# A change to a kernel

A Trainium2 kernel in Tile. Each change is traced through the code before it is run; then its result is given, and at the end why.

## The inputs

From the reference program:

~~~python
kernel_name = 'mk_conv_attn_hybrid_d4_conv_nchw96_1eb0de'
~~~

The reference program's inputs, by name, type and shape:

~~~text
x: float32 [4, 96, 64, 64]
L0_conv_in_norm_g: float32 [96]
L0_conv_in_norm_b: float32 [96]
L0_conv_in_proj_w: float32 [384, 96]
L0_conv_conv_w: float32 [192, 1, 3, 3]
L0_conv_conv_b: float32 [192]
L0_conv_x_proj_w: float32 [4, 38, 192]
L0_conv_dt_w: float32 [4, 192, 6]
L0_conv_dt_b: float32 [4, 192]
L0_conv_A_logs: float32 [768, 16]
L0_conv_Ds: float32 [768]
L0_conv_out_norm_g: float32 [192]
L0_conv_out_norm_b: float32 [192]
L0_conv_out_proj_w: float32 [96, 192]
L1_conv_weight: float32 [96, 96, 3, 3]
L1_conv_bias: float32 [96]
L1_conv_offset_w: float32 [18, 96, 3, 3]
L1_conv_offset_b: float32 [18]
L1_conv_mask_w: float32 [9, 96, 3, 3]
L1_conv_mask_b: float32 [9]
L2_attn_w1: float32 [192, 96]
L2_attn_bn1_gamma: float32 [192]
L2_attn_bn1_beta: float32 [192]
L2_attn_bn1_mean: float32 [192]
L2_attn_bn1_var: float32 [192]
L2_attn_r: float32 [192, 192]
L2_attn_i: float32 [192, 192]
L2_attn_rb: float32 [192]
L2_attn_ib: float32 [192]
L2_attn_w2: float32 [96, 192]
L2_attn_bn2_gamma: float32 [96]
L2_attn_bn2_beta: float32 [96]
L2_attn_bn2_mean: float32 [96]
L2_attn_bn2_var: float32 [96]
L2_ffn_W1: float32 [384, 96]
L2_ffn_b1: float32 [384]
L2_ffn_W2: float32 [96, 384]
L2_ffn_b2: float32 [96]
L3_attn_Wqkv: float32 [96, 288]
L3_attn_bqkv: float32 [288]
L3_attn_Wff: float32 [96, 96]
L3_attn_bff: float32 [96]
L3_ffn_W1: float32 [384, 96]
L3_ffn_b1: float32 [384]
L3_ffn_W2: float32 [96, 384]
L3_ffn_b2: float32 [96]
~~~

## The kernel

This version passes the check below. Parts that the changes do not touch are left out, as marked.

~~~python
from contextlib import ExitStack
import numpy as np
import concourse.bass as bass
import concourse.tile as tile
from concourse import mybir
F32 = mybir.dt.float32
F16 = mybir.dt.float16
BF16 = mybir.dt.bfloat16
F8 = mybir.dt.float8e5
I32 = mybir.dt.int32
U32 = mybir.dt.uint32
AF = mybir.ActivationFunctionType
# ... lines 13 to 15 left out
B, C, H, W = 4, 96, 64, 64
L = H * W
DI, NS, R, KG = 192, 16, 6, 4
D2 = DI - 128
T = 1024
NT = L // T
CH = 512
NCH = L // CH
NR = CH // W
PW = W + 2
# ... lines 26 to 33 left out
def prepare(x, **w):
# ... lines 35 to 73 left out
    dtw = np.concatenate([w["L0_conv_dt_w"], w["L0_conv_dt_b"][:, :, None]], axis=2)
# ... lines 75 to 110 left out
    cen = (np.eye(DI) - 1.0 / DI).astype(f)
# ... lines 112 to 119 left out
    yy, xx = np.divmod(np.arange(L).reshape(32, 128).T, W)
    ki, kj = np.divmod(np.arange(9), 3)
# ... lines 122 to 137 left out
class Step:
    def __init__(self, work, wait=0.0, holds=0, new=False, takes="", frees=""):
        self.work, self.wait, self.holds, self.new = work, wait, holds, new
        self.takes, self.frees = takes.split(), frees.split()
def cost(pe=0.0, dve=0.0, act=0.0, pool=0.0, **more):
    return Step((pe, dve, act, pool), **more)
def wait(us=0.0, **more):
    return Step((0.0,) * 4, us, **more)
NOTHING = wait()
BLOCKED = object()
PE, DVE, ACT, POOL = range(4)
# ... lines 149 to 152 left out
class Clock:
    def __init__(self):
        self.ends = [0.0] * 4
        self.own = 0.0
# ... lines 157 to 159 left out
    def now(self):
        return max(self.ends[DVE], self.due) if self.own is None else self.own
    def unit(self, scanned):
        self.due += PACE
        self.idle, self.beside = max(scanned, self.due), 0.0
    def has_room(self, work, ready):
        now = self.now()
        idle = self.idle if self.own is None else self.own
        if self.own is None and work[DVE] and self.beside >= BESIDE:
            return False
        first = next((e for e in (PE, ACT, DVE, POOL) if work[e]), None)
        if ready > (now if first is None else max(self.ends[first], idle)):
            return False
        return all(not w or e <= now + a for w, e, a in zip(work, self.ends, AHEAD))
    def precede(self, work):
        if self.enter and work[DVE] and self.own is None and self.entered + MARGIN <= self.ends[DVE]:
            self.enter()
    def add(self, engine, us, ready):
        self.ends[engine] = max(self.ends[engine], ready) + us
        return self.ends[engine]
    def queue(self, step, ready):
        end = ready
        for engine in (PE, ACT):
            if step.work[engine]:
                end = self.add(engine, step.work[engine], end)
        ends = [end]
        for engine in (DVE, POOL):
            if step.work[engine]:
                ends.append(self.add(engine, step.work[engine], end))
        self.beside += step.work[DVE]
        return max(ends) + step.wait
class Chain:
    def __init__(self, steps, ready):
# ... lines 193 to 199 stand in the diff
    while True:
        if more and len(active) < width:
            steps = next(chains, None)
            if steps is None:
                more = False
            else:
                active.append(Chain(steps, clock.now()))
                continue
        if not active:
            break
# ... lines 210 to 216 stand in the diff
            if clock.has_room(known.get((chain.kind, chain.done), (1.0,) * 4), chain.ready):
                break
        else:
            yield BLOCKED
            continue
        for tag in chain.takes:
            free[tag] -= 1
        clock.precede(known.get((chain.kind, chain.done), (0.0,) * 4))
        step = next(chain.steps, None)
        if step is None:
            net.hold(-chain.holds)
            active.remove(chain)
            end = max(end, chain.ready)
            continue
        for tag in step.frees:
            free[tag] += 1
        known[chain.kind, chain.done] = step.work
        chain.ready = clock.queue(step, chain.ready)
        chain.done += 1
        net.hold(step.holds - chain.holds)
        chain.holds, chain.new, chain.takes = step.holds, step.new, step.takes
        yield None
    yield wait(max(0.0, end - clock.now()))
class Stream:
    def __init__(self, net, work):
        self.net, self.work, self.ready, self.over, self.piped = net, work, 0.0, False, False
        self.held = 0
    def step(self):
        net = self.net
        net.stream = self
# ... lines 247 to 251 left out
        if step is False:
            self.over = True
            return False
        self.piped = step is None or step is BLOCKED
        if isinstance(step, Step):
            self.ready = net.clock.queue(step, net.clock.now())
        return step is not BLOCKED
class Net:
    def __init__(self, ctx, tc, ins):
        self.tc, self.nc, self.ins = tc, tc.nc, ins
        nc = self.nc
        self.const = ctx.enter_context(tc.tile_pool(name="const", bufs=1))
        self.dram = ctx.enter_context(tc.tile_pool(name="scratch", bufs=1, space=DRAM))
        self.psum = ctx.enter_context(tc.tile_pool(name="mm", bufs=3, space=PSUM))
        for name in ("vecs", "ident", "cen96", "grp3", "add4"):
            setattr(self, name, self.load(name, self.const))
        self.to_row = {}
        for n in (C, DI):
# ... lines 270 to 276 left out
        self.exp_and_log()
# ... lines 278 to 281 left out
    def load(self, name, pool, tag=None):
        src = self.ins[name]
        t = pool.tile(list(src.shape), F32, name="w_" + name, tag=tag or "w_" + name)
        self.nc.sync.dma_start(t, src)
        return t
    def vec(self, col, n=128, p0=0):
        return self.vecs[p0 : p0 + n, col : col + 1]
    def mm(self, name, p=128):
        own = self.own_banks and self.stream is self.streams[0]
        return (self.own_banks if own else self.psum).tile([128, CH], F32, name=name, tag="mm")[:p]
    def has_bank(self):
        if self.own_banks:
            return self.stream.held < (5 if self.stream is self.streams[0] else 3)
# ... lines 295 to 297 left out
    def exp_and_log(self):
        self.nc.scalar.preload_act_table_set("natural_log_exp_and_others")
    def in_program_order(self):
        last = {}
        why = mybir.DependencyInfo(mybir.DependencyClass.NoSync, mybir.DependencyReason.DATA)
        for ins in list(self.nc.cur_bb.bb.instructions):
            if not ins.is_executable:
                continue
            if ins.engine in last:
                self.tc.add_manual_dep(ins, last[ins.engine], why, reason="program order")
            last[ins.engine] = ins.name
    def inv_sqrt_steps(self, out, var, tmp, p):
        nc, eps = self.nc, self.eps[:p]
        nc.scalar.activation(out, var, AF.Ln, bias=eps)
        nc.scalar.activation(out, out, AF.Exp, scale=-0.5)
        nc.scalar.activation(tmp, out, AF.Square)
        yield cost(act=1.9)
# ... lines 315 to 317 left out
        yield cost(dve=2.2)
    def inv_sqrt(self, out, var, tmp, p):
        for _ in self.inv_sqrt_steps(out, var, tmp, p):
# ... lines 321 to 330 left out
        yield cost(dve=0.4)
# ... lines 332 to 334 left out
        yield cost(pe=0.3)
# ... lines 336 to 341 left out
        yield cost(dve=1.6)
# ... lines 343 to 345 left out
        yield cost(pe=0.3)
# ... lines 347 to 349 left out
    def centred(self, x, cen, dst, key, pool, bias=None):
        nc = self.nc
        var = self.mm(f"lnv{key}")
        self.hold(1)
        sqs = {}
        def chain(j):
            yield wait(new=True, takes="sq")
            cs = slice(j * CH, (j + 1) * CH)
            pc = self.mm(f"lnc{key}_{j}")
            nc.tensor.matmul(pc, lhsT=cen, rhs=x[:, cs], start=True, stop=True)
            pc = pc[:C]
            sq = sqs[j] = pool.tile([C, CH], F32, name=f"lnq{key}_{j}", tag="lnq", bufs=4)
            d, view = dst(j)
            if bias is None:
                nc.scalar.activation(sq, pc, AF.Square)
                nc.scalar.copy(d, view(pc))
            else:
                nc.scalar.activation(sq, pc, AF.Square, bias=bias)
                nc.scalar.activation(d, view(pc), AF.Identity, bias=bias)
            yield cost(pe=1.1, act=1.2, frees=f"v{j // 4}")
        def sums(r):
            yield wait(takes=f"v{r}")
# ... lines 372 to 379 left out
            yield cost(pe=1.3, frees="sq sq sq sq")
        def chains():
            for r in range(2):
                for q in range(4):
                    yield chain(4 * r + q)
                yield sums(r)
        yield from pipe(self, chains(), 5, every=-99, sq=4, v0=-3, v1=-3)
# ... lines 387 to 390 left out
    def spread(self, rstd, j, n, key):
        pb = self.mm(f"lnb{key}_{j}")
# ... lines 393 to 397 left out
class Unit:
    def __init__(self, b, k, step, g, i, q):
# ... lines 400 to 407 left out
        self.ts = slice(self.j * T, (self.j + 1) * T)
        self.bc = self.du = None
    def along(self, t):
        return t[:, ::-1] if self.back else t
class Layer0:
    def __init__(self, ctx, net, x1):
        self.net, self.x1 = net, x1
        tc, nc, ins = net.tc, net.nc, net.ins
        wp = ctx.enter_context(tc.tile_pool(name="l0w", bufs=1))
        for name in ("fold", "al", "ds"):
            setattr(self, name, net.load(name, wp))
# ... lines 419 to 425 left out
        self.wc_d = net.dram.tile([C, 9, 256], F32, name="wc_d")
        self.rep = wp.tile([128, 4, 128], BF16, name="rep16")
        self.minus = wp.tile([128, 128], BF16, name="minus")
        nc.vector.tensor_scalar_mul(self.minus, net.ident, -1.0)
        with tc.tile_pool(name="l0prep", bufs=1) as tp:
            nc.vector.tensor_copy(self.rep, net.load("rep", tp))
            w_in = net.load("w_in", tp)
            cw = tp.tile([C, 9, 256], F32, name="cwr")
            nc.sync.dma_start(cw, ins["cw"].partition_broadcast(C))
            nc.vector.tensor_mul(cw, cw, w_in[:, :256].unsqueeze(1).to_broadcast([C, 9, 256]))
            nc.sync.dma_start(self.wc_d, cw)
        dram = net.dram
        self.u_d = [dram.tile([DI, L], F32, name=f"u{b}") for b in range(B)]
        self.z_d = [dram.tile([DI, L], F32, name=f"z{b}") for b in range(B)]
        self.de_d = [dram.tile([KG, DI, L], F32, name=f"de{b}") for b in range(B)]
        self.du_d = [dram.tile([KG, 3, DI, L], BF16, name=f"du{b}") for b in range(B)]
        self.bc_d = [dram.tile([KG, 2 * NS, L], F32, name=f"bcd{b}") for b in range(B)]
        self.y_d = [dram.tile([KG, DI, L], F32, name=f"y{b}") for b in range(B)]
        self.sp = ctx.enter_context(tc.tile_pool(name="l0s", bufs=2))
        self.banks = ctx.enter_context(ExitStack())
        self.ps = self.banks.enter_context(tc.tile_pool(name="l0q", bufs=1, space=PSUM))
# ... lines 447 to 452 stand in the diff
        with tc.tile_pool(name=f"l0u{b}", bufs=1) as up:
            us = []
            yield from self.inputs(b, up, us)
            with tc.tile_pool(name=f"l0b{b}", bufs=1) as sm:
                xp_a, xp_c = (net.load(q, sm) for q in ("xp_a", "xp_c"))
                dtw = net.load("dtw", sm)
# ... lines 459 to 488 stand in the diff
                nc.gpsimd.memset(edge, 0.0)
            yield wait(4.0)
            stats = []
            yield from net.group_norm_stats(x, sm, f"0_{b}", stats)
            mean, rstd = stats
            cen = sm.tile([C, 128], F32, name=f"cen{b}", tag="cen", bufs=1)
            nc.vector.tensor_scalar_mul(cen, net.cen96, rstd)
            yield cost(dve=0.3)
            net.hold(1)
            pb = net.mm(f"cb{b}")
            nc.tensor.matmul(pb[:, 0:1], lhsT=cen, rhs=mean, start=True, stop=True)
            bias = sm.tile([C, 1], F32, name=f"cenb{b}", tag="cenb", bufs=1)
            nc.scalar.mul(bias, pb[:C, 0:1], -1.0)
            net.hold(-1)
            yield cost(pe=0.3, act=0.3)
            yield from net.centred(x, cen, lambda j: (rows(pad, j), as_rows), f"0_{b}", sm, bias)
            rs = net.rstd
            def chain(j):
                pb = net.spread(rs, 32 * (j % 4) + j // 4, C, f"0_{b}")
                yield cost(pe=1.2, holds=1)
                r = rows(pad, j)
                nc.vector.tensor_mul(r, r, as_rows(pb))
                yield cost(dve=0.7)
# ... lines 512 to 575 stand in the diff
            px = net.mm(f"px{b}_{q}_{j}")
            nc.tensor.matmul(px, lhsT=xp_a[:, q, :], rhs=ua, start=True, stop=False)
            yield cost(pe=1.3, holds=1)
# ... lines 579 to 586 stand in the diff
    def steps(self, b, ks, j, us, dtw, sm, xdbl):
        net = self.net
        nc = net.nc
        cs = slice(j * CH, (j + 1) * CH)
        tk = f"{b}_{j}_" + "".join(str(k) for k in ks)
        both = len(ks) == 2
        def tile_of(name, bufs):
# ... lines 594 to 603 stand in the diff
        lw, w1 = tile_of("lw", 1), tile_of("w1", 1)
        nc.scalar.activation(lw, ex, AF.Ln, bias=net.one)
        nc.scalar.activation(w1, ex, AF.Identity, bias=net.one)
        yield cost(pe=2.2 if both else 1.1, act=2.7, holds=1, takes="rl")
        rl = tile_of("rl", 2)
        nc.vector.scalar_tensor_tensor(w1, w1, -1.0, ex, ALU.add, ALU.subtract)
        yield cost(dve=0.7, holds=1)
        nc.gpsimd.tensor_sub(lw, lw, w1)
# ... lines 612 to 618 stand in the diff
                us[1][:, j * NR : (j + 1) * NR, :],
            )
        else:
            nc.vector.tensor_mul(ex, rl, us[2 if both else 0][:, cs])
        parts = ((0, 64, ks[0], 128), (64, 128, ks[1], 128)) if both else ((0, 128, ks[0], 0),)
        for p0, p1, k, c0 in parts:
            nc.sync.dma_start(self.de_d[b][k][c0 : c0 + p1 - p0, cs], rl[p0:p1])
        yield cost(dve=0.7, takes="du", frees="rl")
        du = sm.tile([128, 3, CH], BF16, name=f"du{tk}", tag="du", bufs=2)
        nc.scalar.copy(du[:, 0, :], ex)
        yield cost(act=0.6, new=True)
        pr = net.mm(f"pr{tk}")
        nc.tensor.matmul(pr, lhsT=net.ident, rhs=ex, start=True, stop=False)
        nc.tensor.matmul(pr, lhsT=self.minus, rhs=du[:, 0, :], start=False, stop=True)
        nc.scalar.copy(du[:, 1, :], pr)
        yield cost(pe=1.5, act=0.6, holds=1, frees="ex")
        nc.tensor.matmul(
            pr, lhsT=self.minus, rhs=du[:, 1, :], start=False, stop=True, skip_group_check=True
        )
        nc.scalar.copy(du[:, 2, :], pr)
        yield cost(pe=0.4, act=0.6)
        for p0, p1, k, c0 in parts:
            dst = self.du_d[b][k][:, c0 : c0 + p1 - p0, cs]
            nc.sync.dma_start(dst.rearrange("s c t -> c s t"), du[p0:p1])
        self.ready.update((b, k, both, j) for k in ks)
        yield wait(frees="du")
    def scan(self):
# ... lines 646 to 652 stand in the diff
            for q in range(2)
        ]
        ahead = 5
        loaded = 0
        clock = self.net.clock
        def at(m):
            return units[m] if 0 <= m < len(units) else None
        def made(u):
            return all(
                (u.b, u.k, both, 2 * u.j + h) in self.ready for both in (False, True) for h in range(2)
            )
        for n in range(len(units) + 7):
            for m in range(loaded, min(n + ahead + 1, len(units))):
                while not made(units[m]):
                    yield False
            if n == 0:
                while loaded < ahead:
                    self.fetch(units[loaded], units[loaded - 1] if loaded else None)
                    loaded += 1
                self.decay(at(0))
                self.decay(at(1))
# ... lines 674 to 676 left out
            for period, tick, load in ((24, 12, self.fetch_step), (8, 2, self.fetch_block)):
                u = at(n - n % period + period)
                if n % period == tick and u is not None and made(u):
                    load(u)
            for stage, m in ((self.inflow, n + 1), (self.decay, n + 2)):
                if at(m) is not None:
                    stage(at(m))
            if n % 2 == 1 and at(n - 5) is not None:
# ... lines 685 to 688 left out
            if at(n) is not None:
                self.recur(at(n), at(n - 6).summed if n >= 6 else 0.0)
            if at(n - 2) is not None:
                self.weigh(at(n - 2))
            if n % 2 == 0 and at(n - 6) is not None and at(n - 6).i == 3:
                self.settle(at(n - 6))
            if n % 2 == 1 and at(n - 7) is not None and at(n - 7).i == 3:
                self.store(at(n - 7))
            clock.unit(self.scanned[1])
            self.next = at(n + 1)
            if self.next is not None:
# ... lines 700 to 703 left out
    def fetch(self, u, before):
        sp, nc = self.sp, self.net.nc
        b, k, j, g, ts = u.b, u.k, u.j, u.g, u.ts
        c0 = 64 * g
        halves = [slice(j * T + h * CH, j * T + (h + 1) * CH) for h in range(2)]
        if not u.first_of_step:
            u.bc = before.bc
        elif u.bc is None:
            self.fetch_step(u)
        if u.first_of_step and u.step == 0:
            u.state = sp.tile([128, DI // D8], F32, name=f"st{u.key}", tag="st")
        else:
            u.state = before.state
        if not u.first_of_block:
            u.du, u.sums = before.du, before.sums
        else:
            u.sums = {"add": None}
            if u.du is None:
                self.fetch_block(u)
        if u.i == 1 and u.s == 1 and (k == 0 or u.back):
            add = u.sums["add"] = sp.tile([128, CH], F32, name=f"ad{u.key}", tag="ad", bufs=1)
            src = self.y_d[b][k - 2] if u.back else self.u_d[b]
            for h in range(2):
                nc.scalar.dma_start(add[64 * h : 64 * h + 64], src[c0 : c0 + 64, halves[h]])
        self.net.clock.add(ACT, 0.6, self.scanned[1])
        u.da = sp.tile([128, T], F32, name=f"da{u.key}", tag="da", bufs=6)
        src = self.de_d[b][k][c0 + D8 * u.s : c0 + D8 * u.s + D8, ts]
# ... lines 731 to 736 left out
    def fetch_block(self, u):
        u.du = []
        for q in range(2):
            t = self.sp.tile([96, T], BF16, name=f"du{u.key}_{q}", tag=f"du{q}")
            c0 = 64 * u.g + 32 * q
            self.net.nc.sync.dma_start(t, self.du_d[u.b][u.k][:, c0 : c0 + 32, u.ts])
            u.du.append(t)
    def decay(self, u):
        u.decayed = self.net.clock.add(ACT, 1.15, 0.0)
        a = u.k * (DI // D8) + u.n
        self.net.nc.scalar.activation(u.da, u.da, AF.Exp, scale=self.al[:, a : a + 1])
    def inflow(self, u):
        u.spread = self.net.clock.add(PE, 0.8, self.scanned[1])
# ... lines 750 to 764 left out
    def recur(self, u, free):
        nc, clock = self.net.nc, self.net.clock
        self.scanned = (self.scanned[1], clock.add(DVE, 2.33, max(u.decayed, free)))
        u.hh = self.sp.tile([128, T], F32, name=f"hh{u.key}", tag="hh", bufs=6)
        first = 0.0 if u.step == 0 else u.state[:, u.n : u.n + 1]
# ... lines 770 to 778 left out
    def total(self, u, v):
# ... lines 780 to 782 left out
        if u.i == 0:
            py = u.sums["py"] = self.ps.tile([128, CH], F32, name=f"py{u.key}", tag="py")
            if u.sums["add"] is not None:
                m = self.net.ident if u.back else self.skip[:, u.g, :]
                for q in range(4):
                    qs = slice(32 * q, 32 * q + 32)
                    nc.tensor.matmul(py[qs], lhsT=m[:, qs], rhs=u.sums["add"], start=True, stop=False)
        py = u.sums["py"]
# ... lines 791 to 804 left out
    def store(self, u):
        yb = u.sums["yb"]
        c0 = 64 * u.g
# ... lines 808 to 812 left out
    def behind(self, b):
        net = self.net
        tc, nc, ins = net.tc, net.nc, net.ins
        HB = 2
        while not all((b, 3, j) in self.summed for j in range(NT)):
            yield BLOCKED
        with (
            tc.tile_pool(name=f"l0o{b}", bufs=1, side="right") as big,
            tc.tile_pool(name=f"l0c{b}", bufs=2, side="right") as op,
        ):
            cen_a, cen_c, wo_a, wo_c = (net.load(q, big) for q in ("cen_a", "cen_c", "wo_a", "wo_c"))
            for j0 in range(NCH - HB, -1, -HB):
                if j0 % (NCH // 2) == NCH // 2 - HB:
# ... lines 826 to 832 left out
                    yield wait(4.0)
# ... lines 834 to 840 left out
                def centred(i):
                    j = j0 + i
                    cs = slice(j * CH, (j + 1) * CH)
# ... lines 844 to 848 left out
                    yield wait(5.0)
# ... lines 850 to 853 left out
                    for g, (o, c0, n) in enumerate(((ca, 0, 128), (cc, 128, D2))):
                        pc = net.mm(f"pc{g}{b}_{j}")
# ... lines 856 to 859 left out
                        pc = pc[:n]
# ... lines 861 to 877 left out
                def gated(i):
                    j = j0 + i
                    cs = slice(j * CH, (j + 1) * CH)
# ... lines 881 to 909 left out
class Layer1:
    def __init__(self, ctx, net, x1, x2):
        self.net, self.x1, self.x2 = net, x1, x2
# ... lines 913 to 915 left out
    def cleared(self):
        tc, nc = self.net.tc, self.net.nc
        with tc.tile_pool(name="l1z", bufs=1, side="right") as zp:
# ... lines 919 to 921 left out
            for v in self.views:
                for lo in (0, GW - 2):
                    nc.sync.dma_start(v[lo : lo + 2].rearrange("y x d -> x y d"), zero)
                    yield wait(6.0)
                    nc.sync.dma_start(v[:, lo : lo + 2], zero)
                    yield wait(6.0)
    def image(self, b):
        tc = self.net.tc
        with tc.tile_pool(name=f"l1i{b}", bufs=1, side="right") as ix:
# ... lines 931 to 936 left out
    def before(self, b, idx, wt):
        net = self.net
        tc, nc = net.tc, net.nc
        with tc.tile_pool(name=f"l1o{b}", bufs=1, side="right") as keep:
            om = keep.tile([128, 32, 27], F32, name=f"om{b}", tag="om")
            yield from self.offsets(b, om)
            yield from self.positions(b, om, idx, wt)
    def offsets(self, b, om):
        net = self.net
        tc, nc = net.tc, net.nc
        with tc.tile_pool(name=f"l1a{b}", bufs=1, side="right") as pre:
# ... lines 948 to 950 left out
            pad = pre.tile([C, PW, PW], F32, name=f"pad1_{b}", tag="pad")
            for edge in (pad[:, 0, :], pad[:, PW - 1, :], pad[:, :, 0], pad[:, :, PW - 1]):
                nc.gpsimd.memset(edge, 0.0)
            yield wait(4.0)
# ... lines 955 to 960 left out
            def filled(j):
                cs = slice(j * CH, (j + 1) * CH)
# ... lines 963 to 971 left out
            def chunk(j):
                r0 = j * NR
                po = net.mm(f"po{b}_{j}")
                for k in range(9):
                    dy, dx = divmod(k, 3)
# ... lines 977 to 1003 left out
                for q in range(4):
                    dy, dx = divmod(q, 2)
# ... lines 1006 to 1009 left out
                yield wait(frees="pix")
            yield from pipe(self.net, (chunk(j) for j in range(NCH)), 3, oc=1, pix=2)
    def positions(self, b, om, idx, wt):
        net = self.net
        tc, nc = net.tc, net.nc
        with tc.tile_pool(name=f"l1p{b}", bufs=1, side="right") as pre:
            base = net.load("base", pre)
            yield wait(4.0)
# ... lines 1018 to 1056 left out
    def sample(self, b, idx, wt):
        net = self.net
        tc, nc = net.tc, net.nc
        with tc.tile_pool(name=f"l1g{b}", bufs=1, side="right") as gp:
# ... lines 1061 to 1063 left out
            def taps(t, k0):
                yield wait(takes="g")
                key = f"{b}_{t}_{k0}"
                j, q = divmod(t, 2)
                cs = slice(j * 256, (j + 1) * 256)
                g = gp.tile([128, 3, 4 * C], F32, name=f"g{key}", tag="g", bufs=6)
                for k in range(3):
# ... lines 1071 to 1077 left out
                    yield cost(pool=1.5, wait=7.0 * (k == 2))
# ... lines 1079 to 1086 left out
                if added:
                    weights = wt[:, 9 * t + k0 : 9 * t + k0 + 3, :].unsqueeze(3).to_broadcast([128, 3, 4, C])
# ... lines 1089 to 1092 left out
                first = q == 0 and k0 == 0
# ... lines 1094 to 1125 left out
                yield wait(frees="xo")
            chains = (taps(t, k0) for t in range(4 * NCH) for k0 in (0, 3, 6))
            yield from pipe(self.net, chains, 8, g=6, st=1, xo=1)
class Fourier:
    def __init__(self, ctx, net):
        tc, nc, ins = net.tc, net.nc, net.ins
        self.net = net
        wp = ctx.enter_context(tc.tile_pool(name="l2w", bufs=1))
# ... lines 1134 to 1139 left out
        self.rows = wp.tile([128, DI], F32, name="rows")
# ... lines 1141 to 1145 left out
    def prepare(self, tp):
        net = self.net
        nc, ins = net.nc, net.ins
# ... lines 1149 to 1154 left out
        yield wait(6.0)
# ... lines 1156 to 1164 left out
        yield cost(dve=1.6)
# ... lines 1166 to 1171 left out
        yield cost(dve=1.6)
    def one_matrix(self, d, matrix, key):
        nc = self.net.nc
        def chain(c0):
            pt = self.net.mm(f"f{key}_{c0}").rearrange("p (c j) -> p c j", j=64)
            for c in range(8):
                for part in range(2):
                    nc.tensor.matmul(
                        pt[64 * part : 64 * part + 64, c, :],
                        lhsT=d[:, :, c0 + c],
                        rhs=matrix[:, 64 * part : 64 * part + 64],
                        start=True,
                        stop=True,
                    )
                if c == 3:
                    yield cost(pe=1.1, holds=1)
            nc.scalar.copy(d[:, :, c0 : c0 + 8], pt.rearrange("p c j -> p j c"))
            yield cost(pe=1.1, act=0.7)
        yield from pipe(self.net, (chain(c0) for c0 in range(0, C, 8)), 2)
    def run(self, b, t):
        net = self.net
        tc, nc = net.tc, net.nc
        with tc.tile_pool(name=f"l2b{b}", bufs=1) as big:
            tl = big.tile([C + 1, L], F32, name=f"tl{b}", tag="tl")
            nc.gpsimd.memset(tl[C:], 1.0)
            with tc.tile_pool(name=f"l2n{b}", bufs=2) as pool:
                yield from normed(net, t, tl, f"2_{b}", pool)
            tv = tl.rearrange("c (n1 n2) -> c n1 n2", n2=64)
            with tc.tile_pool(name=f"l2s{b}", bufs=2) as pool:
                for g in range(2):
                    yield from self.half(f"{b}_{g}", g, tv, t, pool, pool)
    def half(self, key, g, tv, t, pool, big):
        net = self.net
# ... lines 1205 to 1207 left out
        rows = self.rows[:, ch].unsqueeze(1).to_broadcast([128, 4, C])
        def hidden(m):
# ... lines 1210 to 1221 left out
            if m == 0:
                for p in (0, 64):
                    first = d[p : p + 1, 0, :]
                    nc.vector.tensor_add(first, first, self.rbib[p : p + 1, ch])
            yield cost(dve=0.6)
        yield from pipe(self.net, (hidden(m) for m in range(0, 64, 4)), 3)
        yield from self.one_matrix(d, self.dft1, f"1_{key}")
        def second(k):
            m2 = pool.tile([128, 4, 128], F32, name=f"m2{key}_{k}", tag="m2", bufs=4)
            nc.sync.dma_start(m2, net.ins["dft2"][:, k : k + 4, :])
            yield wait(5.0, new=True)
# ... lines 1233 to 1237 left out
        yield from pipe(self.net, (second(k) for k in range(0, 64, 4)), 4)
        yield from self.one_matrix(d, self.idft1, f"2_{key}")
        to = t.rearrange("c (n1 n2) -> c n2 n1", n2=64)
        def last(m):
            m2 = pool.tile([128, 8, 64], F32, name=f"i2{key}_{m}", tag="m2", bufs=4)
            nc.sync.dma_start(m2, net.ins["idft2"][:, m : m + 8, :])
            yield wait(5.0, new=True, takes="yt")
# ... lines 1245 to 1255 left out
        yield from pipe(self.net, (last(m) for m in range(0, 64, 8)), 4, yt=1)
def normed(net, t, tl, key, pool):
# ... lines 1258 to 1261 left out
    def chain(j):
        cs = slice(j * CH, (j + 1) * CH)
        pb = net.spread(rs, 32 * (j % 4) + j // 4, C, key)
        yield cost(pe=1.2, holds=1)
        net.nc.vector.tensor_mul(tl[:C, cs], tl[:C, cs], pb)
        yield cost(dve=0.7)
    yield from pipe(net, (chain(j) for j in range(NCH)), 3)
class Ffn:
    def __init__(self, ctx, net, n, b1, b2):
        nc, tc = net.nc, net.tc
        self.net, self.n = net, n
        wp = ctx.enter_context(tc.tile_pool(name=f"f{n}w", bufs=1))
# ... lines 1274 to 1278 left out
        self.bias = wp.tile([128, 4], F32, name=f"bias{n}")
        nc.vector.tensor_copy(self.bias, q)
    def prepare(self, tp):
        net, n = self.net, self.n
        w1, w2 = net.load(f"f{n}w1", tp), net.load(f"f{n}w2", tp)
        yield wait(6.0)
        net.nc.gpsimd.tensor_copy(self.w1, w1, saturate=False)
        net.nc.gpsimd.tensor_copy(self.w2, w2, saturate=False)
        yield cost(pool=1.5)
    def run(self, b, t):
        net, n = self.net, self.n
        tc, nc = net.tc, net.nc
        with tc.tile_pool(name=f"fb{n}_{b}", bufs=1) as big, tc.tile_pool(name=f"fs{n}_{b}", bufs=2) as pool:
            tl = big.tile([C, L], F32, name=f"fl{n}_{b}", tag="tl")
            yield from normed(net, t, tl, f"f{n}_{b}", pool)
            def chunk(j):
                yield wait(takes="xq")
                cs = slice(j * CH, (j + 1) * CH)
# ... lines 1297 to 1310 left out
                if net.own_banks:
                    for g in range(3):
                        bias = self.bias[:, g : g + 1]
                        nc.vector.tensor_scalar(h16[:, g], h16[:, g], bias, 0.0, ALU.add, ALU.max)
                    yield cost(dve=1.5, takes="h8")
                else:
                    for g in range(3):
                        nc.scalar.activation(h16[:, g], h16[:, g], AF.Relu, bias=self.bias[:, g : g + 1])
                    yield cost(act=2.1, takes="h8")
                h8 = pool.tile([128, 3, CH], F8, name=f"h8{key}", tag="h8")
                if net.own_banks:
                    nc.vector.tensor_copy(h8, h16, saturate=False)
                    yield cost(dve=1.0, new=True, takes="o16", frees="h16")
                else:
                    nc.gpsimd.tensor_copy(h8, h16, saturate=False)
                    yield cost(pool=1.5, new=True, takes="o16", frees="h16")
                po = net.mm(f"po{key}")
# ... lines 1328 to 1331 left out
                if net.own_banks:
                    yield cost(pe=1.3, act=0.6, frees="h8")
                    nc.vector.tensor_scalar_add(o16, o16, self.bias[:C, 3:4])
                else:
                    nc.scalar.activation(o16, o16, AF.Identity, bias=self.bias[:C, 3:4])
                    yield cost(pe=1.3, act=1.3, frees="h8")
                nc.vector.tensor_add(t[:, cs], t[:, cs], o16)
                yield cost(dve=1.0, frees="o16")
            yield from pipe(self.net, (chunk(j) for j in range(NCH)), 4, xq=2, h16=2, h8=2, o16=2)
class LinearAttention:
    def __init__(self, ctx, net):
        self.net = net
        wp = ctx.enter_context(net.tc.tile_pool(name="l3w", bufs=1))
        self.wkv, self.wqT, self.wff, self.heads = (net.load(q, wp) for q in ("wkv", "wqT", "wff", "heads"))
    def run(self, b, t):
        net = self.net
        tc, nc = net.tc, net.nc
        with tc.tile_pool(name=f"l3b{b}", bufs=1) as big, tc.tile_pool(name=f"l3s{b}", bufs=2) as pool:
            tl = big.tile([C + 1, L], F32, name=f"tl3{b}", tag="tl")
# ... lines 1351 to 1353 left out
            pa = net.mm(f"pa{b}", C)[:, :C]
            def keys_and_values(m):
                pk = net.mm(f"pk{b}_{m}")[:, : 2 * C].rearrange("p (s c) -> p s c", c=C)
# ... lines 1357 to 1362 left out
            yield from pipe(self.net, (keys_and_values(m) for m in range(32)), 3)
# ... lines 1364 to 1367 left out
            p1 = net.mm(f"p1{b}", C)[:, :128]
# ... lines 1369 to 1372 left out
            p2 = net.mm(f"p2{b}", C + 1)[:, :128]
# ... lines 1374 to 1377 left out
            def chunk(j):
                cs = slice(j * CH, (j + 1) * CH)
                po = net.mm(f"p3{b}_{j}")
                nc.tensor.matmul(po, lhsT=m2, rhs=tl[:, cs], start=True, stop=True)
                yield cost(pe=1.0, holds=1)
                nc.vector.scalar_tensor_tensor(t[:, cs], po[:C], net.vec(V_BFF, C), t[:, cs], ALU.add, ALU.add)
                yield cost(dve=0.8)
            yield from pipe(self.net, (chunk(j) for j in range(NCH)), 3)
class Layers23:
    def __init__(self, ctx, net, x2, out):
        self.net, self.x2, self.out = net, x2, out
# ... lines 1389 to 1392 left out
    def prepare(self):
        with self.net.tc.tile_pool(name="l23t", bufs=1) as tp:
            for layer in (self.ffn2, self.ffn3, self.fourier):
                yield from layer.prepare(tp)
    def image(self, b):
        net = self.net
        while b not in self.net.sampled:
            yield BLOCKED
        with net.tc.tile_pool(name=f"t{b}", bufs=1) as tp:
            t = tp.tile([C, L], F32, name=f"t{b}", tag="t")
            net.nc.sync.dma_start(t, self.x2[b])
            yield wait(4.0)
            yield from self.fourier.run(b, t)
            yield from self.ffn2.run(b, t)
            yield from self.attn.run(b, t)
            yield from self.ffn3.run(b, t)
            yield NOTHING
            net.nc.sync.dma_start(self.out[b], t)
def layer0(net, x1):
    net.x1 = x1
def layer1(net, x1, x2):
    net.x2 = x2
def layers23(net, x2, out):
    with ExitStack() as ctx:
# ... lines 1417 to 1423 stand in the diff
            yield from l0.before(2)
            yield from l0.before(3)
# ... lines 1426 to 1431 stand in the diff
                yield from l1.image(b)
        streams = net.streams = [Stream(net, ends()), Stream(net, middle())]
        clock = net.clock
        def go():
            return any([stream.step() for stream in (streams if net.sampling_last else streams[::-1])])
        def alone():
            if clock.own is None:
                clock.own = max(clock.ends)
            if not go():
                clock.own += 0.5
        for goes in l0.scan():
            if not goes:
                alone()
                continue
            if clock.own is not None:
                clock.due = max(clock.due, clock.own + PACE)
                clock.idle = max(clock.idle, clock.due)
                clock.own = None
            while go():
                pass
        l0.banks.close()
        net.own_banks = ctx.enter_context(net.tc.tile_pool(name="own", bufs=5, space=PSUM))
        while not all(stream.over for stream in streams):
            alone()
        net.in_program_order()
def kernel(**inputs):
    import concourse.bacc as bacc
    from concourse.bass_utils import run_bass_kernel_spmd
    arrays = {f"in_{n}": v for n, v in prepare(**{n: np.asarray(v) for n, v in inputs.items()}).items()}
    nc = bacc.Bacc("TRN2", target_bir_lowering=False, num_devices=1)
    ins = {
        n[3:]: nc.dram_tensor(n, v.shape, mybir.dt.from_np(v.dtype), kind="ExternalInput").ap()
        for n, v in arrays.items()
    }
    out = nc.dram_tensor("out_0", (B, C, L), F32, kind="ExternalOutput").ap()
    with tile.TileContext(nc) as tc, ExitStack() as ctx:
        net = Net(ctx, tc, ins)
        between = ctx.enter_context(tc.tile_pool(name="between", bufs=1, space=DRAM))
# ... lines 1470 to 1475 left out
    return r.results[0]["out_0"].reshape(B, C, H, W)
~~~

## The check

Each version is built for the chip and then run in the instruction-level simulator with its race detector on. The run must end, and the outputs must be finite and agree with the reference within bounds. A version can fail by a data race, a semaphore race, a deadlock, NaN or inf, wrong values, a read of memory that it has not written, or a refusal by the build. The simulator fills memory that was never written with NaN and refuses most reads of bytes that still belong to an earlier tile. Tile gives a tile its slot at its first write; tiles of one tag take their slots in the order in which the code first writes them, while other ready work may be reordered; a deadlock over slots is found when the kernel is built. The race detector takes semaphore waits and drains, with what follows from them, as order. Queue order serves between TensorE's matmuls and transposes, except in the row-tile case below; on another engine it does not order a compute instruction's write after an earlier compute instruction's read, whatever the distance. It also counts as data races, when nothing orders them, two engines on one PSUM bank and 32-partition quadrant, reads included; two matmuls from different row tiles of one tiling mode into one bank and quadrant; and two Pool instructions in which different Q7 cores both read or both write the same 16 partitions, the cores being counted from each operand's start partition. A wait on an engine's compute instruction covers its earlier compute instructions. Most reads of SBUF or PSUM bytes last written under another tensor's name are refused, padding included.

## Change 1, to the kernel above

~~~diff
--- before.py
+++ after.py
@@ -193,7 +193,7 @@
         self.steps, self.ready = steps, ready
         self.done, self.holds, self.new, self.takes = 0, 0, True, []
         self.kind = steps.gi_code
-def pipe(net, chains, width, every=0, **tiles):
+def pipe(net, chains, width, every=0, lane=None, **tiles):
     chains, active = iter(chains), []
     clock, known, more = net.clock, net.known, True
     end, free = clock.now(), tiles
@@ -210,7 +210,11 @@
         for n, chain in enumerate(active):
             if chain.new and not net.has_bank():
                 continue
-            if any(a.done <= chain.done + every for a in active[:n]):
+            if any(
+                a.done <= chain.done + every
+                for a in active[:n]
+                if lane is None or (a.kind is lane) == (chain.kind is lane)
+            ):
                 continue
             if not all(free[tag] > 0 for tag in chain.takes):
                 continue
@@ -447,6 +451,39 @@
         self.ready, self.summed = set(), set()
         self.scanned = (0.0, 0.0)
         self.settled = 0.0
+    def first(self):
+        net = self.net
+        tc, nc = net.tc, net.nc
+        b = 0
+        with tc.tile_pool(name=f"l0u{b}", bufs=1) as up, tc.tile_pool(name=f"l0b{b}", bufs=1) as sm:
+            us = []
+            x = self.tokens(b, up, us)
+            xp_a, xp_c = (net.load(q, sm) for q in ("xp_a", "xp_c"))
+            dtw = net.load("dtw", sm)
+            xdbl = {}
+            with tc.tile_pool(name=f"l0a{b}", bufs=1) as big, tc.tile_pool(name=f"l0i{b}", bufs=1) as cp:
+                pad = big.tile([C, PW, PW], F32, name=f"pad{b}", tag="pad")
+                weights = self.conv_weights(b, cp)
+                yield from self.normed_rows(b, x, pad)
+                def rows_first():
+                    yield self.conv(b, 0, pad, us, weights, cp)
+                    for j in range(NCH):
+                        if j + 1 < NCH:
+                            yield self.conv(b, j + 1, pad, us, weights, cp)
+                        yield self.projected(b, j, us, xp_a, xp_c, sm, xdbl, (0,), f"c{j}")
+                        for ks in ((0,), (0, 2), (2,)):
+                            yield self.steps(b, ks, j, us, dtw, sm, xdbl)
+                tokens = {f"c{j}": 0 for j in range(NCH)}
+                yield from pipe(
+                    net, rows_first(), 6, every=2, lane=Layer0.conv.__code__,
+                    ex=3, lw=1, rl=2, du=2, zt=1, **tokens,
+                )
+            def columns():
+                for j in range(NCH):
+                    yield self.projected(b, j, us, xp_a, xp_c, sm, xdbl, (1,))
+                    for ks in ((1,), (1, 3), (3,)):
+                        yield self.steps(b, ks, j, us, dtw, sm, xdbl)
+            yield from pipe(net, columns(), 5, every=2, ex=3, lw=1, rl=2, du=2)
     def before(self, b):
         net = self.net
         tc, nc, ins = net.tc, net.nc, net.ins
@@ -459,30 +496,41 @@
                 yield wait(4.0)
                 xdbl = {}
                 def chains():
-                    yield self.projected(b, 0, us, xp_a, xp_c, sm, xdbl)
+                    yield self.projected(b, 0, us, xp_a, xp_c, sm, xdbl, (1, 0))
                     for j in range(NCH):
                         for ks in ((1,), (0, 1), (3,), (2, 3), (0,), (2,)):
                             yield self.steps(b, ks, j, us, dtw, sm, xdbl)
                         if j + 1 < NCH:
-                            yield self.projected(b, j + 1, us, xp_a, xp_c, sm, xdbl)
+                            yield self.projected(b, j + 1, us, xp_a, xp_c, sm, xdbl, (1, 0))
                 yield from pipe(self.net, chains(), 5, every=2, ex=3, lw=1, rl=2, du=2)
-    def inputs(self, b, up, us):
-        tc, nc, ins = self.net.tc, self.net.nc, self.net.ins
+    @staticmethod
+    def rows(pad, j):
+        return pad[:, 1 + j * NR : 1 + (j + 1) * NR, 1 : 1 + W]
+    @staticmethod
+    def as_rows(t):
+        return t.rearrange("p (h w) -> p h w", w=W)
+    def tokens(self, b, up, us):
         xa = up.tile([128, L], F32, name=f"xa{b}", tag="xa")
         xc = up.tile([128, L], F32, name=f"xc{b}", tag="xc")
         us += [xa, xa.rearrange("p (h w) -> p w h", w=W), xc]
         x = xa[:C]
-        nc.sync.dma_start(x, ins["x"][b])
-        def rows(pad, j):
-            return pad[:, 1 + j * NR : 1 + (j + 1) * NR, 1 : 1 + W]
-        def as_rows(t):
-            return t.rearrange("p (h w) -> p h w", w=W)
+        self.net.nc.sync.dma_start(x, self.net.ins["x"][b])
+        return x
+    def inputs(self, b, up, us):
+        tc = self.net.tc
+        x = self.tokens(b, up, us)
         with tc.tile_pool(name=f"l0a{b}", bufs=1) as big:
             pad = big.tile([C, PW, PW], F32, name=f"pad{b}", tag="pad")
-            yield from self.normed_rows(b, x, pad, rows, as_rows)
-            yield from self.convolved(b, pad, xa, xc, rows, as_rows)
-    def normed_rows(self, b, x, pad, rows, as_rows):
-        net = self.net
+            yield from self.normed_rows(b, x, pad)
+            with tc.tile_pool(name=f"l0i{b}", bufs=1) as sm:
+                weights = self.conv_weights(b, sm)
+                yield wait(4.0)
+                yield from pipe(
+                    self.net, (self.conv(b, j, pad, us, weights, sm) for j in range(NCH)), 2,
+                    zt=1, **{f"c{j}": 0 for j in range(NCH)},
+                )
+    def normed_rows(self, b, x, pad):
+        net, rows, as_rows = self.net, self.rows, self.as_rows
         tc, nc = net.tc, net.nc
         with tc.tile_pool(name=f"l0n{b}", bufs=2) as sm:
             for edge in (pad[:, 0, :], pad[:, PW - 1, :], pad[:, :, 0], pad[:, :, PW - 1]):
@@ -512,64 +560,67 @@
                 nc.scalar.activation(r, r, AF.Identity, scale=net.vec(V_ING, C), bias=net.vec(V_INB, C))
                 yield cost(act=0.8)
             yield from pipe(self.net, (chain(j) for j in range(NCH)), 3)
-    def convolved(self, b, pad, xa, xc, rows, as_rows):
-        net = self.net
-        tc, nc, ins = net.tc, net.nc, net.ins
-        with tc.tile_pool(name=f"l0i{b}", bufs=1) as sm:
-            wc = sm.tile([C, 9, 256], F32, name=f"wc{b}", tag="wc")
-            nc.sync.dma_start(wc, self.wc_d)
-            wz = sm.tile([C, 256], F32, name=f"wz{b}", tag="wz")
-            nc.sync.dma_start(wz, ins["w_in"][:, 256:])
-            yield wait(4.0)
-            xct_v = xc.rearrange("p (w h) -> p h w", h=H)
-            def chain(j):
-                cs = slice(j * CH, (j + 1) * CH)
-                r0 = j * NR
-                for g in range(2):
-                    pp = net.mm(f"pc{g}_{b}_{j}")
-                    for q in range(9):
-                        dy, dx = divmod(q, 3)
-                        nc.tensor.matmul(
-                            pp,
-                            lhsT=wc[:, q, g * 128 : (g + 1) * 128],
-                            rhs=pad[:, r0 + dy : r0 + dy + NR, dx : dx + W],
-                            start=(q == 0),
-                            stop=(q == 8),
-                        )
-                        if q < 8:
-                            yield cost(pe=0.8, holds=1)
-                    if g == 0:
-                        nc.scalar.activation(xa[:, cs], pp, AF.Silu, bias=net.vec(V_CBA))
-                    else:
-                        nc.scalar.activation(xc[:64, cs], pp[:64], AF.Silu, bias=net.vec(V_CBC, 64))
-                        nc.scalar.activation(
-                            xct_v[64:, r0 : r0 + NR, :],
-                            as_rows(pp[64:]),
-                            AF.Silu,
-                            bias=net.vec(V_CBC, 64, 64),
-                        )
-                    net.exp_and_log()
-                    yield cost(pe=0.8, act=4.0, new=True, takes="zt" if g else "")
-                zts = []
-                for g, (c0, n) in enumerate(((0, 128), (128, D2))):
-                    pz = net.mm(f"pz{g}_{b}_{j}")
-                    nc.tensor.matmul(pz, lhsT=wz[:, c0 : c0 + 128], rhs=rows(pad, j), start=True, stop=True)
-                    zt = sm.tile([128, CH], F32, name=f"zt{g}_{b}_{j}", tag=f"zt{g}")
-                    nc.scalar.activation(zt[:n], pz[:n], AF.Silu)
-                    zts.append((c0, n, zt))
-                net.exp_and_log()
-                yield cost(pe=2.0, act=3.8)
-                for c0, n, zt in zts:
-                    nc.sync.dma_start(self.z_d[b][c0 : c0 + n, cs], zt[:n])
-                nc.sync.dma_start(self.u_d[b][:128, cs], xa[:, cs])
-                nc.sync.dma_start(self.u_d[b][128:, cs], xc[:64, cs])
-                yield wait(frees="zt")
-            yield from pipe(self.net, (chain(j) for j in range(NCH)), 2, zt=1)
-    def projected(self, b, j, us, xp_a, xp_c, sm, xdbl):
+    def conv_weights(self, b, sm):
+        nc = self.net.nc
+        wc = sm.tile([C, 9, 256], F32, name=f"wc{b}", tag="wc")
+        nc.sync.dma_start(wc, self.wc_d)
+        wz = sm.tile([C, 256], F32, name=f"wz{b}", tag="wz")
+        nc.sync.dma_start(wz, self.net.ins["w_in"][:, 256:])
+        return wc, wz
+    def conv(self, b, j, pad, us, weights, sm):
+        net, rows, as_rows = self.net, self.rows, self.as_rows
+        nc = net.nc
+        wc, wz = weights
+        xa, _, xc = us
+        xct_v = xc.rearrange("p (w h) -> p h w", h=H)
+        cs = slice(j * CH, (j + 1) * CH)
+        r0 = j * NR
+        for g in range(2):
+            pp = net.mm(f"pc{g}_{b}_{j}")
+            for q in range(9):
+                dy, dx = divmod(q, 3)
+                nc.tensor.matmul(
+                    pp,
+                    lhsT=wc[:, q, g * 128 : (g + 1) * 128],
+                    rhs=pad[:, r0 + dy : r0 + dy + NR, dx : dx + W],
+                    start=(q == 0),
+                    stop=(q == 8),
+                )
+                if q < 8:
+                    yield cost(pe=0.8, holds=1)
+            if g == 0:
+                nc.scalar.activation(xa[:, cs], pp, AF.Silu, bias=net.vec(V_CBA))
+            else:
+                nc.scalar.activation(xc[:64, cs], pp[:64], AF.Silu, bias=net.vec(V_CBC, 64))
+                nc.scalar.activation(
+                    xct_v[64:, r0 : r0 + NR, :],
+                    as_rows(pp[64:]),
+                    AF.Silu,
+                    bias=net.vec(V_CBC, 64, 64),
+                )
+            net.exp_and_log()
+            yield cost(pe=0.8, act=4.0, new=True, takes="zt" if g else "")
+        zts = []
+        for g, (c0, n) in enumerate(((0, 128), (128, D2))):
+            pz = net.mm(f"pz{g}_{b}_{j}")
+            nc.tensor.matmul(pz, lhsT=wz[:, c0 : c0 + 128], rhs=rows(pad, j), start=True, stop=True)
+            zt = sm.tile([128, CH], F32, name=f"zt{g}_{b}_{j}", tag=f"zt{g}")
+            nc.scalar.activation(zt[:n], pz[:n], AF.Silu)
+            zts.append((c0, n, zt))
+        net.exp_and_log()
+        yield cost(pe=2.0, act=3.8)
+        for c0, n, zt in zts:
+            nc.sync.dma_start(self.z_d[b][c0 : c0 + n, cs], zt[:n])
+        nc.sync.dma_start(self.u_d[b][:128, cs], xa[:, cs])
+        nc.sync.dma_start(self.u_d[b][128:, cs], xc[:64, cs])
+        yield wait(frees=f"zt c{j}")
+    def projected(self, b, j, us, xp_a, xp_c, sm, xdbl, qs, takes=""):
         net = self.net
         nc = net.nc
         cs = slice(j * CH, (j + 1) * CH)
-        for q in (1, 0):
+        if takes:
+            yield wait(new=True, takes=takes)
+        for q in qs:
             xd = sm.tile([NX, CH], F32, name=f"xd{b}_{q}_{j}", tag=f"xd{q}")
             hp = slice(64 * q, 64 * q + 64)
             ua = us[0][:, cs] if q == 0 else us[1][:, j * NR : (j + 1) * NR, :]
@@ -579,8 +630,8 @@
             nc.tensor.matmul(px, lhsT=xp_c[hp], rhs=us[2][hp, cs], start=False, stop=True)
             nc.scalar.activation(xd, px[:NX], AF.Identity, bias=net.vec(V_X1, NX))
             xdbl[q, j] = xd
-            yield cost(pe=1.3, act=0.7, new=q == 1)
-        for q in (1, 0):
+            yield cost(pe=1.3, act=0.7, new=q == 1 and len(qs) > 1)
+        for q in qs:
             nc.sync.dma_start(self.bc_d[b][q][:, cs], xdbl[q, j][: 2 * NS])
             nc.sync.dma_start(self.bc_d[b][q + 2][:, cs], xdbl[q, j][64 + R + 1 :])
         yield NOTHING
@@ -594,10 +645,9 @@
             return sm.tile([128, CH], F32, name=f"{name}{tk}", tag=name, bufs=bufs)
         yield wait(new=True, takes="ex lw")
         pd = net.mm(f"pd{tk}")
-        for k in ks:
-            q = k % 2
-            o, m = (pd[64 * q : 64 * q + 64], slice(128, DI)) if both else (pd, slice(0, 128))
-            nc.tensor.matmul(o, lhsT=dtw[:, k, m], rhs=xdbl[q, j], start=True, stop=True)
+        for i, k in enumerate(ks):
+            o, m = (pd[64 * i : 64 * i + 64], slice(128, DI)) if both else (pd, slice(0, 128))
+            nc.tensor.matmul(o, lhsT=dtw[:, k, m], rhs=xdbl[k % 2, j], start=True, stop=True)
         ex = tile_of("ex", 3)
         nc.scalar.activation(ex, pd, AF.Abs)
         nc.scalar.activation(ex, ex, AF.Exp, scale=-1.0)
@@ -612,7 +662,17 @@
         yield cost(pool=1.3, holds=1)
         nc.vector.scalar_tensor_tensor(rl, pd, 0.0, lw, ALU.max, ALU.add)
         yield cost(dve=0.7, frees="lw")
-        if not both and ks[0] % 2:
+        if both and ks[0] % 2 == ks[1] % 2:
+            q, xc = ks[0] % 2, us[2]
+            own, far = slice(64 * q, 64 * q + 64), slice(64 - 64 * q, 128 - 64 * q)
+            turned = xc.rearrange("p (a b) -> p b a", a=64)
+            nc.vector.tensor_mul(ex[own], rl[own], xc[own, cs])
+            nc.vector.tensor_mul(
+                ex[far].rearrange("p (a b) -> p a b", b=64),
+                rl[far].rearrange("p (a b) -> p a b", b=64),
+                turned[far, j * NR : (j + 1) * NR, :],
+            )
+        elif not both and ks[0] % 2:
             nc.vector.tensor_mul(
                 ex.rearrange("p (w h) -> p w h", h=H),
                 rl.rearrange("p (w h) -> p w h", h=H),
@@ -646,7 +706,7 @@
         units = [
             Unit(b, k, step, g, i, q)
             for b in range(B)
-            for k in (1, 3, 0, 2)
+            for k in ((1, 3, 0, 2) if b else (0, 1, 3, 2))
             for step in range(NT)
             for g in range(NG)
             for i in range(4)
@@ -1417,7 +1477,7 @@
         l0 = Layer0(ctx, net, net.x1)
         l1 = Layer1(ctx, net, net.x1, x2)
         def ends():
-            yield from l0.before(0)
+            yield from l0.first()
             l23 = Layers23(ctx, net, x2, out)
             yield from l23.prepare()
             yield from l0.before(1)
@@ -1426,6 +1486,8 @@
             for b in range(B):
                 yield from l23.image(b)
         def middle():
+            while not l0.scanned[1]:
+                yield BLOCKED
             yield from l1.cleared()
             for b in range(B):
                 yield from l0.behind(b)
~~~

### Trace

**Step 1. Inventory of the diff.**
- `pipe`: new argument `lane`; lag is compared only between chains on the same side of `lane`.
- `first()`: new path for image 0, with pools l0u, l0b, l0a, l0i open together and tokens `c0`..`c7`.
- `before`: passes `(1, 0)` to `projected`.
- `rows`, `as_rows`, `tokens`, `inputs`, `normed_rows`, `conv_weights`, `conv`: old `convolved` split up; `conv` also frees `c{j}`.
- `projected`: `qs`, `takes`; tags xd0/xd1 (one slot each), bc_d.
- `steps`: pd halves placed by position in `ks`; new branch for (0, 2) and (1, 3).
- `scan`: order 0, 1, 3, 2 for b = 0.
- `ends` calls `first`; `middle` yields BLOCKED until `l0.scanned[1]` is nonzero.

**Step 2. Lane test and liveness.** `self.kind = steps.gi_code` and `lane=Layer0.conv.__code__` are the same object for every `self.conv(...)` generator, so `is` holds. With `lane=None` the old test remains. Active list at width 6: conv0, conv1, proj0, steps (0,), (0,2), (2,). Can these block each other? proj0 stops at `yield wait(new=True, takes=takes)` until conv0's last yield frees `c0`. conv0 has nothing ahead of it on its side. conv1 trails by three steps, then takes `zt` after conv0's `frees=f"zt c{j}"`. When conv0 leaves, conv2 enters behind steps (2,); proj1 follows it. In a middle trip, proj4 waits for `c4`, and conv4 was yielded one round earlier. In the last trip conv8 is skipped by `if j + 1 < NCH`, and proj7 waits for conv7, already listed. Every taken token has an earlier chain that frees it: no cycle.

**Step 3. PSUM banks under the mix.** Tag mm has three slots. conv holds one during its nine matmuls (`holds=1`, not `new`), releases it, then needs `has_bank` because of `new=True`. Two convs and one step can hold three banks. conv then proceeds without `new` to its activation and releases. Of the counted tags a step holding pd waits only for `rl`, which an earlier step frees before it reaches its own `new` for pr. In the z step pz0 is fully read by its activation before pz1's matmul is emitted, so one free bank serves both. The single-q `projected` ends with `new=q == 1 and len(qs) > 1`, false, and allocates no further bank. The inside of `has_bank` is left out in part, but every new allocation still stands behind a `new` flag. No slot cycle comes from these lines.

**Step 4. xd slots, one buffer each.** Could projected(j+1) write xd0 before the steps of j have issued their reads? With `takes`, the xd write is in the segment entered at done = 2, so every earlier non-conv chain must have done > 4; pd's matmul is emitted in the segment entered at done = 1. In `columns()` there is no `takes`: the write comes at done = 1, so earlier chains need done > 3. Reads precede either way. In the other direction, steps at done = 1 need projected done > 3 or finished. The single-q form yields 3 times without `takes` and must have ended; with it, done = 4 follows the bc_d DMAs. `xdbl[k % 2, j]` exists: q = 0 for (0,), (0,2), (2,), q = 1 for (1,), (1,3), (3,).

**Step 5. Other tags.** ex = 3, lw = 1, rl = 2, du = 2 match bufs; w1 has one buffer and its last read, `nc.gpsimd.tensor_sub(lw, lw, w1)`, precedes `frees="lw"`. zt0/zt1 have one slot each and `zt=1` is freed after the z DMAs. The columns pipe starts with fresh counts only after the first pipe has ended and all its accessors are emitted.

**Step 6. The same-q branch of `steps`.** For ks = (0,2): pd[0:64] gets k = 0 channels 128..191, pd[64:128] gets k = 2, matching `parts`. Both are rows. xc[:64] is in row order, so `own` = 0:64 reads `xc[own, cs]`. xc[64:] was written through `"p (w h) -> p h w"`, index w·64+h. `turned` is `"p (a b) -> p b a"` with a = w, b = h, so `turned[64:, 8j:8j+8, :]` is [64, 8 rows, 64 w]: row chunk j. Trip 0 reads rows 0..7, trip 3 rows 24..31, trip 7 rows 56..63. conv j wrote exactly those through `xct_v[64:, r0 : r0 + NR, :]`, and its writes are emitted before `c{j}` is freed. Is the turned half the same channels? The bias `net.vec(V_CBC, 64, 64)` and the old (0,1) case use it as channels 128..191 again.

For ks = (1,3): own = 64:128 reads column order directly; far = 0:64 has index h·64+w, a = h, b = w, so `turned[:64, 8j:8j+8, :]` is eight columns by 64 h, as column order requires. All eight convs are finished by then. The shapes of ex, rl and turned are all [64, 8, 64]. Both SBUF inputs start at the same partition, 0 or 64, so the quadrant hang in the Trainium skill's VectorE page does not apply. Two writes cover all of ex before ACT copies it and PE reads it.

**Step 7. The old cases through `enumerate`.** (0,1): i = 0, 1 equals q; (2,3): likewise. Offsets are unchanged, and these pairs go past the new branch to the old ones.

**Step 8. Rows-first reads.** projected q = 0 reads `us[0][:, cs]` and `us[2][0:64, cs]`, both written by conv j. x lies in xa[:C]; conv overwrites xa only after `normed_rows` has been exhausted, and pad is separate. pad's edges are set in `normed_rows`. wc and wz are loaded by DMA into cp, which stays open through the pipe; columns does not touch cp or pad after they close.

**Step 9. Activation tables.** Silu now falls between steps using Exp and Ln. Each conv segment with Silu calls `net.exp_and_log()` before its yield, so no foreign segment runs on the Silu set. The ScalarE page of the Trainium skill says a missing set gives silent garbage, but that this is normally prevented by a load put before every activation that needs one; correctness does not rest on this restore.

**Step 10. Scan order.** `src = self.y_d[b][k - 2] if u.back else self.u_d[b]`: 2 needs 0, 3 needs 1. Order 0, 1, 3, 2 keeps both. 1→3 was adjacent before too; 0→2 is now farther apart. `behind` waits for (b, 3, j), and k = 2 stays last as before. k = 0 first needs u_d halves: conv j stored them before `c{j}`. `made` needs (0,0,False,·) and (0,0,True,·): (0,) and (0,2) add them, and (2,) completes k = 2. The bc_d writes precede `ready.update`.

**Step 11. Middle blocked.** `scanned` starts at (0.0, 0.0). Until the first `recur`, `scan` yields False and `alone()` steps `ends`, which needs nothing from `middle`. `recur` then makes `scanned[1]` at least 2.33, and `cleared` begins.

**Step 12. Space.** New peak: l0u 32 KiB, pad about 17 KiB, wc, wz and zt about 14 KiB, l0n and l0b together. The scan pool's tiles are partly left out, so the total cannot be formed. l23 weights and images are not open yet at that time, and `behind` comes much later.

**Step 13. Weighing.** No fault was found. What stays uncertain is the unformed space total and the unseen part of `has_bank`. The riskiest new access is `turned[far, j * NR : (j + 1) * NR, :]`, closed by the conv write to `xct_v[64:, r0 : r0 + NR, :]` and the `c{j}` token. The forecast is that the version passes.

Verdict before the run: it passes the check (chance of passing: 82 in 100).

### Result

The version passed the check. It also gave the right result on a Trainium2 chip.

## Why change 1 passed

A near version read memory that it had not written, or went out of bounds:

~~~text
RuntimeError: Attempt to read data for psum tensor pd0_0_02_417 (id: 32) accessed memory that's potentially conflicting with
  - pz1_0_1_385 (line 295, 
~~~

From that version to this one:

~~~diff
--- before.py
+++ after.py
@@ -646,8 +646,7 @@
         yield wait(new=True, takes="ex lw")
         pd = net.mm(f"pd{tk}")
-        for k in ks:
-            q = k % 2
-            o, m = (pd[64 * q : 64 * q + 64], slice(128, DI)) if both else (pd, slice(0, 128))
-            nc.tensor.matmul(o, lhsT=dtw[:, k, m], rhs=xdbl[q, j], start=True, stop=True)
+        for i, k in enumerate(ks):
+            o, m = (pd[64 * i : 64 * i + 64], slice(128, DI)) if both else (pd, slice(0, 128))
+            nc.tensor.matmul(o, lhsT=dtw[:, k, m], rhs=xdbl[k % 2, j], start=True, stop=True)
         ex = tile_of("ex", 3)
         nc.scalar.activation(ex, pd, AF.Abs)
~~~

The easiest place to break was the stacked pair `(0, 2)` or `(1, 3)`, which `first()` introduces. `steps` reads the whole 128-partition `pd`, so both halves need a write. The loop `for i, k in enumerate(ks)` with `pd[64 * i : 64 * i + 64]` gives 0:64 to the first direction and 64:128 to the second, as `parts` expects. `xdbl[k % 2, j]` still picks the operand by parity.

The near version placed the half by `q = k % 2`. For `(0, 2)` both matmuls write `pd[0:64]`, the second over the first; for `(1, 3)` both write 64:128. The other half keeps the bank's earlier content. The message names that tile: `pd0_0_02` is b = 0, j = 0, ks (0, 2), conflicting with `pz1_0_1`, conv 1's second z bank under the same `mm` tag. The reading instruction is likely `nc.scalar.activation(ex, pd, AF.Abs)`, the first read of `pd`.

The deciding rule, that most reads of bytes last written under another tile's name are refused, comes from the check and the message. The old loop was safe in the passing kernel because its pairs, `(0, 1)` and `(2, 3)`, have an even member first and an odd one second, so parity equals position.

The trace in hindsight. The forecast was right. Steps 6 and 7, on the halves of `pd`, hold. Step 6 decided it: `pd[0:64]` for k = 0 and `pd[64:128]` for k = 2, with step 7 showing the old pairs unchanged. It did not spell out that placement by parity would leave half of `pd` unwritten.

Recounted: the xd lags in step 4 (done > 4 with `takes`, > 3 without) and the 32, 17 and 14 KiB in step 12 agree with the code.

Step 10 on `behind` rests on left-out lines, since those that fill `self.summed` are not printed; steps 3 and 12 admit unseen lines. The result settles the doubts over space and `has_bank` for this build.

To carry over. When a change pairs new indices in a tile whose halves are placed by parity, work out each pair's destination slices and check that together they cover everything the next instruction reads.
